# Router logits computed expert-major in 32-column blocks on TensorE and turned back to token-major by a VectorE block transpose

A Trainium2 kernel in raw Bass, reviewed for correctness before it was run.

## The reference

~~~python
import numpy as np
import jax
import jax.numpy as jnp
def _softmax(x, axis=-1):
    return jax.nn.softmax(x, axis=axis)
def _gelu(x):
    return jax.nn.gelu(x, approximate=True)
def _silu(x):
    return jax.nn.silu(x)
def _sigmoid(x):
    return jax.nn.sigmoid(x)
def _layernorm(x, axis=-1, eps=1e-05):
    m = jnp.mean(x, axis=axis, keepdims=True)
    v = jnp.var(x, axis=axis, keepdims=True)
    return (x - m) / jnp.sqrt(v + eps)
def _scatter_add(tgt, idx, src, axis=0):
    return tgt.at[idx].add(src)
def _segment_sum(src, seg, n):
    return jax.ops.segment_sum(src, seg, n)
kernel_name = 'mk_perceiver_d1_seqx_r4_9c2898'
def setup_inputs(seed: int=0):
    np.random.seed(seed)
    _w = jnp.asarray
    def _rec_inputs():
        import jax
        import jax.numpy as jnp
        _rk = jax.random.key(seed)
        x = -0.000125 + 0.9999 * jax.random.normal(jax.random.fold_in(_rk, 1), (16, 64, 1024), jnp.float32)
        _lenS = 64 - jax.random.randint(jax.random.fold_in(_rk, 7), (16,), 0, max(1, 64 // 4) + 1, jnp.int32)
        _lenS2 = 1024 - jax.random.randint(jax.random.fold_in(_rk, 8), (16,), 0, max(1, 1024 // 4) + 1, jnp.int32)
        _ctx_4096P = jax.random.normal(jax.random.fold_in(_rk, 11), (16, 16, 1024), jnp.float32)
        _ctx_4096c = jax.random.dirichlet(jax.random.fold_in(_rk, 511), 0.3 * jnp.ones((16,), jnp.float32), (16, 1024))
        _ctx_4096t = jnp.einsum('bsk,bkd->bsd', _ctx_4096c, _ctx_4096P)
        _ctx_4096t = _ctx_4096t * jax.lax.rsqrt(jnp.mean(jnp.square(_ctx_4096t)) + 1e-12) * 0.953939
        ctx_4096 = -5.72187e-05 + 0.999849 * (_ctx_4096t + 0.3 * jax.random.normal(jax.random.fold_in(_rk, 611), (16, 1024, 1024), jnp.float32))
        return (x, ctx_4096)
    x, ctx_4096 = _rec_inputs()
    def _L0_xattn_setup():
        import jax, jax.numpy as jnp
        import numpy as np
        QMIN = 0.0
        QMAX = 255.0
        def fake_quant(x, scale, zp):
            s = scale.reshape(())
            z = zp.reshape(())
            q = jnp.clip(jnp.round(x / s + z), QMIN, QMAX)
            return (q - z) * s
        key = jax.random.key(seed)
        k1, k2 = jax.random.split(key)
        B, M, K, N = (4, 512, 1024, 1024)
        x1 = jax.random.normal(k1, (B, M, K), dtype=jnp.float32)
        x2 = jax.random.normal(k2, (B, K, N), dtype=jnp.float32)
        x1_scale = jnp.full((1,), 8.0 / 255.0, dtype=jnp.float32)
        x1_zp = jnp.full((1,), 128.0, dtype=jnp.float32)
        x2_scale = jnp.full((1,), 8.0 / 255.0, dtype=jnp.float32)
        x2_zp = jnp.full((1,), 128.0, dtype=jnp.float32)
        return {'x1': x1, 'x2': x2, 'x1_scale': x1_scale, 'x1_zp': x1_zp, 'x2_scale': x2_scale, 'x2_zp': x2_zp}
    _L0_xattn_all = _L0_xattn_setup()
    _L0_xattn_in = {k: v for k, v in _L0_xattn_all.items() if k in ('x1_scale', 'x1_zp', 'x2_scale', 'x2_zp')}
    del _L0_xattn_all
    def _L0_attn_setup():
        import math
        import jax, jax.numpy as jnp
        import numpy as np
        NUM_HEADS = 32
        HIDDEN = 1024
        HEAD_DIM = HIDDEN // NUM_HEADS
        NEG_INF = -1e+30
        def _alibi_slopes(n: int) -> jnp.ndarray:
            cp2 = 2 ** math.floor(math.log2(n))
            base = 2.0 ** (-2.0 ** (-(math.log2(cp2) - 3)))
            slopes = base ** np.arange(1, cp2 + 1, dtype=np.float64)
            if cp2 != n:
                extra_base = 2.0 ** (-2.0 ** (-(math.log2(2 * cp2) - 3)))
                rem = min(cp2, n - cp2)
                extra = extra_base ** np.arange(1, 1 + 2 * rem, 2, dtype=np.float64)
                slopes = np.concatenate([slopes, extra])
            return jnp.asarray(slopes, dtype=jnp.float32)
        key = jax.random.key(seed)
        k1, k2, k3 = jax.random.split(key, 3)
        B, S = (2, 512)
        hidden_states = jax.random.normal(k1, (B, S, HIDDEN), dtype=jnp.float32)
        Wqkv = jax.random.normal(k2, (HIDDEN, NUM_HEADS * HEAD_DIM + 2 * HEAD_DIM), dtype=jnp.float32) * 0.02
        Wo = jax.random.normal(k3, (HIDDEN, HIDDEN), dtype=jnp.float32) * 0.02
        return {'hidden_states': hidden_states, 'Wqkv': Wqkv, 'Wo': Wo}
    _L0_attn_all = _L0_attn_setup()
    _L0_attn_in = {k: v for k, v in _L0_attn_all.items() if k in ('Wqkv', 'Wo')}
    del _L0_attn_all
    def _L0_ffn_setup():
        import jax, jax.numpy as jnp
        import numpy as np
        @jax.custom_vjp
        def ste_sign(w):
            return jnp.sign(w)
        def _ste_fwd(w):
            return (jnp.sign(w), w)
        def _ste_bwd(w, g):
            mask = ((w > -1) & (w < 1)).astype(g.dtype)
            return (g * mask,)
        ste_sign.defvjp(_ste_fwd, _ste_bwd)
        key = jax.random.key(seed)
        k = jax.random.split(key, 6)
        B, S, H, O, E = (4, 512, 1024, 1024, 8)
        return {'x': jax.random.normal(k[0], (B, S, H), dtype=jnp.float32), 'weight': jax.random.normal(k[1], (O, H), dtype=jnp.float32) * 0.02, 'bias': jax.random.normal(k[2], (O,), dtype=jnp.float32) * 0.02, 'gate_w': jax.random.normal(k[3], (E, H), dtype=jnp.float32) * 0.02, 'in_channel_scale': jax.random.normal(k[4], (E, H), dtype=jnp.float32), 'out_channel_scale': jax.random.normal(k[5], (E, O), dtype=jnp.float32)}
    _L0_ffn_all = _L0_ffn_setup()
    _L0_ffn_in = {k: v for k, v in _L0_ffn_all.items() if k in ('weight', 'bias', 'gate_w', 'in_channel_scale', 'out_channel_scale')}
    del _L0_ffn_all
    return {'x': x, 'ctx_4096': ctx_4096, 'L0_xattn_x1_scale': _L0_xattn_in['x1_scale'], 'L0_xattn_x1_zp': _L0_xattn_in['x1_zp'], 'L0_xattn_x2_scale': _L0_xattn_in['x2_scale'], 'L0_xattn_x2_zp': _L0_xattn_in['x2_zp'], 'L0_attn_Wqkv': _L0_attn_in['Wqkv'], 'L0_attn_Wo': _L0_attn_in['Wo'], 'L0_ffn_weight': _L0_ffn_in['weight'], 'L0_ffn_bias': _L0_ffn_in['bias'], 'L0_ffn_gate_w': _L0_ffn_in['gate_w'], 'L0_ffn_in_channel_scale': _L0_ffn_in['in_channel_scale'], 'L0_ffn_out_channel_scale': _L0_ffn_in['out_channel_scale']}
def reference(x, ctx_4096, L0_xattn_x1_scale, L0_xattn_x1_zp, L0_xattn_x2_scale, L0_xattn_x2_zp, L0_attn_Wqkv, L0_attn_Wo, L0_ffn_weight, L0_ffn_bias, L0_ffn_gate_w, L0_ffn_in_channel_scale, L0_ffn_out_channel_scale):
    import jax
    import jax.numpy as jnp
    def _L0_xattn_ref(x1, x2, x1_scale, x1_zp, x2_scale, x2_zp):
        import jax, jax.numpy as jnp
        import numpy as np
        QMIN = 0.0
        QMAX = 255.0
        def fake_quant(x, scale, zp):
            s = scale.reshape(())
            z = zp.reshape(())
            q = jnp.clip(jnp.round(x / s + z), QMIN, QMAX)
            return (q - z) * s
        q1 = fake_quant(x1, x1_scale, x1_zp)
        q2 = fake_quant(x2, x2_scale, x2_zp)
        return jnp.matmul(q1, q2)
    def _L0_attn_ref(hidden_states, Wqkv, Wo):
        import math
        import jax, jax.numpy as jnp
        import numpy as np
        NUM_HEADS = 32
        HIDDEN = 1024
        HEAD_DIM = HIDDEN // NUM_HEADS
        NEG_INF = -1e+30
        def _alibi_slopes(n: int) -> jnp.ndarray:
            cp2 = 2 ** math.floor(math.log2(n))
            base = 2.0 ** (-2.0 ** (-(math.log2(cp2) - 3)))
            slopes = base ** np.arange(1, cp2 + 1, dtype=np.float64)
            if cp2 != n:
                extra_base = 2.0 ** (-2.0 ** (-(math.log2(2 * cp2) - 3)))
                rem = min(cp2, n - cp2)
                extra = extra_base ** np.arange(1, 1 + 2 * rem, 2, dtype=np.float64)
                slopes = np.concatenate([slopes, extra])
            return jnp.asarray(slopes, dtype=jnp.float32)
        B, S, H = hidden_states.shape
        nH, d = (NUM_HEADS, HEAD_DIM)
        scale = d ** (-0.5)
        qkv = hidden_states @ Wqkv
        q = qkv[..., :nH * d].reshape(B, S, nH, d)
        k = qkv[..., nH * d:nH * d + d]
        v = qkv[..., nH * d + d:]
        scores = jnp.einsum('bqhd,bkd->bhqk', q, k) * scale
        pos_q = jnp.arange(S)[:, None]
        pos_k = jnp.arange(S)[None, :]
        slopes = _alibi_slopes(nH)
        alibi = slopes[:, None, None] * (pos_k - pos_q).astype(jnp.float32)
        causal = pos_k <= pos_q
        scores = jnp.where(causal[None, None], scores + alibi[None], NEG_INF)
        probs = jax.nn.softmax(scores, axis=-1)
        attn = jnp.einsum('bhqk,bkd->bqhd', probs, v).reshape(B, S, H)
        return attn @ Wo
    def _L0_ffn_ref(x, weight, bias, gate_w, in_channel_scale, out_channel_scale):
        import jax, jax.numpy as jnp
        import numpy as np
        @jax.custom_vjp
        def ste_sign(w):
            return jnp.sign(w)
        def _ste_fwd(w):
            return (jnp.sign(w), w)
        def _ste_bwd(w, g):
            mask = ((w > -1) & (w < 1)).astype(g.dtype)
            return (g * mask,)
        ste_sign.defvjp(_ste_fwd, _ste_bwd)
        B, S, H = x.shape
        xf = x.reshape(-1, H)
        router_logits = xf @ gate_w.T
        routing = jax.nn.softmax(router_logits.astype(jnp.float32), axis=1).astype(x.dtype)
        in_scale = routing @ in_channel_scale
        out_scale = routing @ out_channel_scale
        wb = ste_sign(weight)
        out = xf * in_scale @ wb.T * out_scale + bias
        return out.reshape(B, S, -1)
    x = x + _L0_xattn_ref(_layernorm(x, axis=-1), ctx_4096, L0_xattn_x1_scale, L0_xattn_x1_zp, L0_xattn_x2_scale, L0_xattn_x2_zp)
    x = x + _L0_attn_ref(_layernorm(x, axis=-1), L0_attn_Wqkv, L0_attn_Wo)
    x = x + _L0_ffn_ref(_layernorm(x, axis=-1), L0_ffn_weight, L0_ffn_bias, L0_ffn_gate_w, L0_ffn_in_channel_scale, L0_ffn_out_channel_scale)
    return x
_drawn_inputs = setup_inputs
def setup_inputs(seed=0):
    import zlib
    import numpy as np
    out = dict(_drawn_inputs(seed))
    spreads = {}
    factors = {'L0_attn_Wqkv': 8.0, 'L0_attn_Wo': 8.0, 'L0_ffn_bias': 64.0}
    for name, (base, spread) in spreads.items():
        noise = np.random.default_rng([zlib.crc32(name.encode()), seed]).standard_normal(out[name].shape)
        drawn = base * np.exp(spread * noise) if base else spread * noise
        out[name] = jnp.asarray(drawn.astype(out[name].dtype))
    for name, factor in factors.items():
        out[name] = (out[name] * factor).astype(out[name].dtype)
    return out
~~~

## The kernel before

This version passed the check below.

Parts that the change does not touch are left out, as marked.

~~~python
from contextlib import ExitStack
import numpy as np
import concourse.bass as bass
from concourse import mybir
F32 = mybir.dt.float32
F16 = mybir.dt.float16
BF16 = mybir.dt.bfloat16
U8 = mybir.dt.uint8
FP8 = mybir.dt.float8e4
I16 = mybir.dt.int16
I32 = mybir.dt.int32
ALU = mybir.AluOpType
ACT = mybir.ActivationFunctionType
AX = mybir.AxisListType
P = 128
B, S, H = 16, 64, 1024
TILES = B * S // P
NH, D = 32, 32
NQKV = NH * D + 2 * D
KT = H // P
E = 8
HALF = 512
EPS = 1e-5
NEG_INF = -1e30
SCALE = float(D) ** -0.5
C_W, C_LN, C_ATT, C_XS = 256.0, 1024.0, 16.0, 16.0
ITEMS = 8
RING = 4
BRING = 6
XBUFS = 4
BASE = 1024.0
BASE_PAIR = float(np.array([0x64006400], np.uint32).view(np.float32)[0])
def alibi_table():
    base = 2.0 ** (-2.0 ** (-(np.log2(NH) - 3)))
    slopes = (base ** np.arange(1, NH + 1, dtype=np.float64)).astype(np.float32)
    pos = np.arange(S, dtype=np.float32)
    d = pos[None, :] - pos[:, None]
    t = slopes.reshape(2, 2, 2, 2, 2).transpose(2, 0, 3, 1, 4).reshape(2, 1, NH // 2, 1) * d[None, :, None, :]
    t = np.where(d[None, :, None, :] <= 0, t, np.float32(NEG_INF))
    return np.ascontiguousarray(t.reshape(P, NH // 2 * S).astype(np.float32))
class Step:
    def __init__(self, i):
        self.i = i
        self.next = i + 1 < TILES
    def is_step(self, *steps):
        return self.i in steps
    def use(self, name):
        return TURNS[name, self.i - (name not in ("T10", "T11", "Tk")) + 2 * (name == "T0")]
    def bank(self, name):
        return self.use(name) % 2
    def turn(self, name):
        return self.use(name) // 2
def turns():
    def of(t, names):
        return [(n, t) for n in names.split()]
    uses = of(0, "T0") + of(1, "T0") + of(0, "T10 T11 Tk PT00 PT01") + of(1, "T10 T11")
    uses += of(0, "O0") + of(1, "Tk") + of(0, "PT10 PT11 O1")
    uses += of(1, "PT00 PT01 O0 PT10 PT11 O1")
    uses += of(0, "T20 T21 rl rT is0 is1")
    for i in range(2, TILES + 1):
        if i > 2:
            uses += of(i - 1, "PT00 PT01 O0 PT10 PT11 O1")
        uses += of(i, "T10 T11 Tk") if i < TILES else []
        uses += of(i - 1, "T20 T21 rl rT is0 is1")
    return {use: n for n, use in enumerate(uses)}
TURNS = turns()
class Chain:
    def __init__(self, e, sem):
        self.e, self.sem, self.n = e, sem, 0
    def link(self, ins):
        ins.then_inc(self.sem, 1)
        self.n += 1
        self.e.wait_ge(self.sem, self.n)
def run_steps(entry, step_0, step_1, opening, burst, tail):
    entry()
    step_0(Step(0))
    step_1(Step(1), Step(2))
    burst(Step(2))
    for i in range(3, TILES):
        opening(Step(i))
        burst(Step(i))
    tail(Step(TILES), Step(TILES + 1))
def at_least(e, sem, value):
    if value > 0:
        e.wait_ge(sem, value)
def build(nc, x, context, wqkv, wo, w_t, bias, quant_in, small_in, scales_in, alibi, out):
    ctx = ExitStack()
    with ctx:
        def sb(name, shape, dt):
            return ctx.enter_context(nc.sbuf_tensor(name, shape, dt))
        def sem(name):
            return ctx.enter_context(nc.semaphore(name))
        Wqkv = [sb(f"Wqkv_{p}", [P, KT, NQKV], F16) for p in ("hi", "lo")]
        Wo_hl = sb("Wo", [P, 2, KT, H], F16)
        Wo = [Wo_hl[:, p] for p in range(2)]
        sgn = sb("sgn", [P, KT, H], FP8)
        under_wo = Wo_hl[:, :, :, :].rearrange("p a k n -> p (a k n)").bitcast(F32)
        under_sgn = sgn[:, :, :].rearrange("p k n -> p (k n)").bitcast(F32)
        wqkv_raw = [under_wo[:, k * NQKV:(k + 1) * NQKV] for k in range(KT - 1)] + [under_sgn[:, 0:NQKV]]
        alibi_sb = sb("alibi_sb", [P, NH // 2 * S], F32)
        bias_sb = sb("bias_sb", [P, H], F32)
        small_sb = sb("small_sb", [P, 4 + KT * E], F32)
        gate_sb = small_sb[:, 4:].rearrange("p (k e) -> p k e", e=E)
        sign_sb, lower_sb, pair_sb = small_sb[0:4 * E, 0:1], small_sb[0:4 * E, 1:2], small_sb[:, 2:4]
        scales = sb("scales", [4 * E, 2, H], F16)
        insc, outsc = scales[:, 0, :], scales[:, 1, :]
        ident = sb("ident", [P, P], F32)
        ident_h = sb("ident_h", [P, P], F16)
        zfrac = sb("zfrac", [P, 3, S], BF16)
        zflag = sb("zflag", [P, 1], I32)
        consts = sb("consts", [P, 2], F32)
        quant = sb("quant", [P, 4], F32)
        (qS1, qZ1, qS2, qZ2) = (quant[:, k:k + 1] for k in range(4))
        qpar = sb("qpar", [P, 10], F32)
        (qR1, qR2, qZi, qF, qZ2s, qS12, qC, qKf, qT1, qT2) = (qpar[:, k:k + 1] for k in range(10))
        zi32 = sb("zi32", [P, 1], I32)
        ring = sb("ring", [P, RING, 2 * H], F32)
        b16 = sb("b16", [P, BRING, 2, H], F16)
        b8 = b16[:, :, :, :].rearrange("p c k n -> p c (k n)").bitcast(U8)\
            .rearrange("p c (n two) -> p c n two", two=2)[:, :, :, 0]
        bfill = b16[:, :, :, :].rearrange("p c k n -> p (c k n)").bitcast(F32)
        X = [sb(f"X{k}", [P, H], F32) for k in range(XBUFS)]
        XL = sb("XL", [P, H], F32)
        a16 = sb("a16", [P, H], F16)
        aq = a16[:, :].bitcast(I16)
        aT = sb("aT", [P, KT, P], F16)
        T16 = [sb(f"T16_{p}", [P, KT, P], F16) for p in ("hi", "lo")]
        XS = [sb(f"XS_{p}", [P, KT, P], F16) for p in ("hi", "lo")]
        ln2T = sb("ln2T", [P, KT, P], F32)
        attT = [sb(f"attT_{p}", [P, KT, P], F16) for p in ("hi", "lo")]
        k_sb = sb("k_sb", [P, P], F32)
        qT = [sb(f"qT_{p}", [P, 2, KT, S], F16) for p in ("hi", "lo")]
        kbd = [sb(f"kbd_{p}", [P, 2, 2 * S], F16) for p in ("hi", "lo")]
        vbd = [[sb(f"vbd{k}_{p}", [P, 2, 2 * D], F16) for p in ("hi", "lo")] for k in range(2)]
        Pr = sb("Pr", [P, 2, NH // 2 * S], F32)
        PT = [sb(f"PT_{p}", [P, 2, HALF], F16) for p in ("hi", "lo")]
        tok = sb("tok", [P, H], F32)
        st = [sb(f"st{k}", [P, 2, 6], F32) for k in range(3)]
        small = sb("small", [P, 21], F32)
        mv = [small[:, 2 * k:2 * k + 2] for k in range(3)]
        rstd = [small[:, 6 + 2 * k:8 + 2 * k] for k in range(3)]
        rowsum = small[:, 15:17]
        rs = small[:, 17:21]
        mx = sb("mx", [P, 2, 16], F32)
        rt = sb("rt", [P, 4 * E], F32)
        rstack = sb("rstack", [P, 4, E], F16)
        rT = sb("rT", [4 * E, P], F16)
        C = ctx.enter_context(nc.psum_tensor("C", [P, 2, HALF], F32))
        T = ctx.enter_context(nc.psum_tensor("T", [P, 2, HALF], F32))
        R = ctx.enter_context(nc.psum_tensor("R", [P, 4, HALF], F32))
        s_quant = sem("s_quant")
        s_const = sem("s_const")
        s_alibi = sem("s_alibi")
        s_bias = sem("s_bias")
        s_warm = sem("s_warm")
        s_ld = [sem(f"s_ld{k}") for k in range(RING)]
        s_rf = [sem(f"s_rf{k}") for k in range(RING)]
        s_lw = [sem(f"s_lw{k}") for k in range(KT)]
        s_x = [sem(f"s_x{k}") for k in range(2)]
        s_scales = sem("s_scales")
        s_out = sem("s_out")
        s_init = sem("s_init")
        s_prep = sem("s_prep")
        s_whi = sem("s_whi")
        s_wlo = sem("s_wlo")
        s_fill = sem("s_fill")
        s_ctx = sem("s_ctx")
        s_st = [sem(f"s_st{k}") for k in range(3)]
        s_rstd = [sem(f"s_rstd{k}") for k in range(3)]
        s_a = sem("s_a")
        s_row = sem("s_row")
        s_xc = sem("s_xc")
        s_T0 = sem("s_T0")
        s_aT = sem("s_aT")
        s_x1 = sem("s_x1sum")
        s_xl1 = sem("s_xl1")
        s_T1 = sem("s_T1")
        s_t1hi = sem("s_t1hi")
        s_kv = sem("s_kv")
        s_qT = sem("s_qT")
        s_k = sem("s_k")
        s_vhi = sem("s_vhi")
        s_v = sem("s_v")
        s_Tk = sem("s_Tk")
        s_khi = sem("s_khi")
        s_qhi = sem("s_qhi")
        s_qlo = sem("s_qlo")
        s_sc = sem("s_sc")
        s_stt = sem("s_stt")
        s_mx = sem("s_mx")
        s_sub = [sem(f"s_sub{b}") for b in range(2)]
        s_exp = sem("s_exp")
        s_PT = sem("s_PT")
        s_pthi = sem("s_pthi")
        s_pv = sem("s_pv")
        s_rcp = sem("s_rcp")
        s_nrm = sem("s_nrm")
        s_ohi = sem("s_ohi")
# ... lines 199 to 203 left out
        s_rl = sem("s_rl")
        s_nmx = sem("s_nmx")
        s_rexp = sem("s_rexp")
        s_rst = sem("s_rst")
# ... lines 208 to 217 left out
        s_end = sem("s_end")
        s_free = [sem(f"s_free{k}") for k in range(2)]
        s_dve = sem("s_dve")
        s_step = sem("s_step")
# ... lines 222 to 259 left out
        last_sums = (R[:, 2, :], C[:, 0, 0:HALF // 2], C[:, 1, 0:HALF // 2])
        last_cols = (slice(0, HALF), slice(HALF, 3 * HALF // 2), slice(3 * HALF // 2, H))
        last_rows = (slice(0, 2), slice(2, 4), slice(4, KT))
        def last_scales(c):
            return R[:, 3, :] if c == 2 else T[:, Step(TILES).bank(f"is{c}"), 0:HALF // 2]
        block = ctx.enter_context(nc.Block())
        @block.sync
        def _(e):
# ... lines 268 to 282 left out
            def loads(t):
# ... lines 284 to 291 left out
                if t == 0:
                    for k in range(2):
                        e.dma_start(scales_raw[k], scales_in[:, k, :]).then_inc(s_scales, 16)
                    e.dma_start(small_sb[:, :], small_in).then_inc(s_const, 16)
                load_context(t, 6, 2)
                if t > 3:
# ... lines 298 to 313 left out
            e.wait_ge(s_y, (TILES - 1) * 2)
            store(TILES - 2, slice(0, H))
            for n in range(2):
                e.wait_ge(s_y, (TILES - 1) * 2 + n + 1)
# ... lines 318 to 323 left out
        def _(e):
            chain = Chain(e, s_pool)
            link = chain.link
            e.memset(rs[:, 3:4], 0.0).then_inc(s_warm, 1)
            e.memset(bfill[:, BRING * H // 2:], BASE_PAIR).then_inc(s_fill, 1)
            for m in (ident, ident_h):
# ... lines 330 to 354 left out
            def total(t, n):
                cols, x_t = slice(n * HALF, (n + 1) * HALF), X[t % XBUFS]
                e.wait_ge(s_fe, t * 2 + n + 1)
                if n == 0:
# ... lines 359 to 434 left out
        def _(e):
# ... lines 436 to 513 left out
            def t2_copy(s, c):
                m = s.i - 1
                e.wait_ge(s_T2, m * 2 + c + 1)
                hi_part(ln2T[:, 4 * c:4 * c + 4, :].rearrange("p k t -> p (k t)"),
                        T[:, s.bank(f"T2{c}"), :], 1.0, s_free[s.bank(f"T2{c}")])
            def q_hi(s, c):
                e.wait_ge(s_qT, s.i * 2 + c + 1)
# ... lines 521 to 533 left out
            def t0_copy(s):
# ... lines 535 to 537 left out
                e.activation(aT[:, :, :].rearrange("p k t -> p (k t)"), T[:, bank, :].bitcast(F16),
                             ACT.Identity).then_inc(s_free[bank], 1)
            def router_exp(s):
                m = s.i - 1
                e.wait_ge(s_nmx, m + 1)
                e.activation(rt[:, E:2 * E], rt[:, 0:E], ACT.Exp, bias=rs[:, 0:1]).then_inc(s_rexp, 1)
            def rt_copy(s):
                m = s.i - 1
                e.wait_ge(s_rT, m + 1)
                at_least(e, s_os, m)
                hi_part(rT[:, :], T[0:4 * E, s.bank("rT"), :].bitcast(F16)[:, 0:P], 1.0,
                        s_free[s.bank("rT")])
            def xs_hi(s, c):
                m = s.i - 1
                e.wait_ge(s_xs, m * 2 + c + 1)
                if c == 0:
                    at_least(e, s_ffn, m * 2)
                hi_part(XS[0][:, 4 * c:4 * c + 4, :], ln2T[:, 4 * c:4 * c + 4, :], 1.0, s_xshi)
            e.dma_start(X[0][:, :], x_v[0]).then_inc(s_x[0], 16)
            e.wait_ge(s_warm, 1)
            e.wait_ge(s_fill, 2)
            e.activation(rs[:, 2:3], rs[:, 3:4], ACT.Identity)
            e.wait_ge(s_prep, 1)
            def entry():
# ... lines 562 to 697 left out
            def tail(s, last):
# ... lines 699 to 713 left out
                for c, rows in enumerate(last_rows):
                    e.wait_ge(s_xs, t * 2 + c + 1)
                    hi_part(XS[0][:, rows, :], ln2T[:, rows, :], 1.0, s_xshi)
                outscale_copy(last)
            run_steps(entry, step_0, step_1, opening, burst, tail)
        @block.vector
        def _(e):
# ... lines 721 to 734 left out
            link(e.reciprocal(qR1, qS1))
            link(e.tensor_scalar(zi32[:, :], qZ1, 0.0, 255.0, ALU.max, ALU.min))
            link(e.tensor_copy(qZi, zi32[:, :]))
            link(e.tensor_tensor(qF, qZi, qZ1, ALU.subtract))
# ... lines 739 to 786 left out
            def norm0_quant(t):
                link(e.tensor_scalar(aq, aq, 0.0, 255.0, ALU.max, ALU.min))
                at_least(e, s_xc, t)
                e.tensor_scalar(a16[:, :], aq, qZi, None, ALU.subtract, ALU.add,
# ... lines 791 to 810 left out
            def t1_lo(s, c):
                bank = s.bank(f"T1{c}")
                e.wait_ge(s_t1hi, s.i * 2 + c + 1)
                sl = slice(4 * c, 4 * c + 4)
                lo_part(T16[1][:, sl, :].rearrange("p k t -> p (k t)"), T[:, bank, :],
                        T16[0][:, sl, :].rearrange("p k t -> p (k t)"), C_LN, s_free[bank])
            def v_lo(s):
                e.wait_ge(s_vhi, s.i + 1)
                hi, lo = vbd[s.i % 2]
                for b in range(2):
                    for h in range(2):
                        at = (slice(h * S, (h + 1) * S), b, slice(h * D, (h + 1) * D))
                        last = e.scalar_tensor_tensor(lo[at], C[b * S:(b + 1) * S, 0, D:2 * D],
                                                      1.0 / (C_W * C_LN), hi[at],
                                                      ALU.mult, ALU.subtract)
                last.then_inc(s_v, 1)
# ... lines 827 to 830 left out
            def k_lo(s):
                bank = s.bank("Tk")
                e.wait_ge(s_khi, s.i + 1)
                for j in range(2):
                    at = (slice(None), slice(None), slice(j * S, (j + 1) * S))
                    last = e.scalar_tensor_tensor(kbd[1][at], T[:, bank, 0:P]
                                                  .rearrange("p (b k) -> p b k", b=2),
                                                  pair_sb[:, j:j + 1], kbd[0][at],
                                                  ALU.mult, ALU.subtract)
                last.then_inc(s_free[bank], 1)
            def scores_in(t, h, b):
                e.wait_ge(s_sc, t * 2 + h + 1)
                if piece(t, h, b) == 0:
                    e.wait_ge(s_alibi, 16)
                at_least(e, s_PT, piece(t - 1, h, b) + 1)
                rows, bias_rows = (r.rearrange("p (r c) -> p r c", r=2)
                                   for r in (heads(h, b), alibi_sb[:, h * HALF:(h + 1) * HALF]))
                e.scalar_tensor_tensor(rows, scores_to(t, h)[:, :, b * 256:(b + 1) * 256], SCALE, bias_rows,
                                       ALU.mult, ALU.add).then_inc(s_stt, 1)
            def row_max(t, h, b):
                e.wait_ge(s_stt, piece(t, h, b) + 1)
                e.tensor_reduce(of_heads(h, b), by_head(h, b), AX.X, ALU.max).then_inc(s_mx, 1)
            def row_sum(t, h, b):
                e.wait_ge(s_exp, piece(t, h, b) + 1)
                link(e.tensor_reduce(of_heads(h, b), by_head(h, b), AX.X, ALU.add))
                e.reciprocal(of_heads(h, b), of_heads(h, b)).then_inc(s_rcp, 1)
            def pt_lo(s, h, b):
                bank = s.bank(f"PT{h}{b}")
                e.wait_ge(s_pthi, piece(s.i - 1, h, b) + 1)
                lo_part(PT[1][:, b, :], T[:, bank, :], PT[0][:, b, :], 1.0, s_free[bank])
            def o_lo(s, h):
                bank = s.bank(f"O{h}")
                e.wait_ge(s_ohi, (s.i - 1) * 2 + h + 1)
                for b in range(2):
                    last = e.scalar_tensor_tensor(
                        attT_half(1, h)[:, b, :, :],
                        T[:, bank, b * 256:(b + 1) * 256].rearrange("p (g t) -> p g t", t=S),
                        C_ATT, attT_half(0, h)[:, b, :, :], ALU.mult, ALU.subtract)
                last.then_inc(s_free[bank], 1)
            def x2(s, n):
                m = s.i - 1
                x_m = X[m % XBUFS]
                e.wait_ge(s_wo, m * 2 + n + 1)
                cols = slice(n * HALF, (n + 1) * HALF)
                e.scalar_tensor_tensor(x_m[:, cols], project_to(m, n), 1.0 / (C_W * C_ATT), x_m[:, cols],
                                       ALU.mult, ALU.add).then_inc(s_x2, 1)
                e.wait_ge(s_x2, m * 2 + n + 1)
                if n == 0:
                    half_stats(2, x_m, 0)
                else:
                    stats(2, x_m, (1,))
            def last_norm2(m):
                e.wait_ge(s_T1, TILES * 2)
                e.wait_ge(s_rstd[2], m + 1)
                for n in range(2):
                    cols = slice(n * HALF, (n + 1) * HALF)
                    e.tensor_scalar(tok[:, cols], X[m % XBUFS][:, cols], mv[2][:, 0:1],
                                    rstd[2][:, 1:2], ALU.subtract, ALU.mult).then_inc(s_xl2, 1)
            def norm2(s):
                m = s.i - 1
                at_least(e, s_y, (s.i - 1) * 2)
                norm(2, m, XL, X[m % XBUFS], lambda ins: ins.then_inc(s_xl2, 1))
            def router_max(s):
                m, bank = s.i - 1, s.bank("rl")
                e.wait_ge(s_rl, m + 1)
                e.tensor_copy(rt[:, 0:E], T[:, bank, 0:E]).then_inc(s_free[bank], 1)
                e.wait_ge(s_free[bank], s.turn("rl") + 1)
                e.tensor_reduce(rs[:, 0:1], rt[:, 0:E], AX.X, ALU.max, negate=True).then_inc(s_nmx, 1)
            def router_probs(s):
                m = s.i - 1
                e.wait_ge(s_rexp, m + 1)
                link(e.tensor_reduce(rs[:, 1:2], rt[:, E:2 * E], AX.X, ALU.add))
                link(e.reciprocal(rs[:, 2:3], rs[:, 1:2]))
                link(e.tensor_scalar(rt[:, 2 * E:3 * E], rt[:, E:2 * E], rs[:, 2:3], None, ALU.mult))
                at_least(e, s_rT, m)
                r2 = rt[:, 2 * E:3 * E].unsqueeze(1).broadcast_to([P, 2, E])
                link(e.tensor_copy(rstack[:, 0:2, :], r2))
                e.tensor_tensor(rstack[:, 2:4, :], r2, rstack[:, 0:2, :], ALU.subtract)\
                    .then_inc(s_rst, 1)
            def xs(s, c):
                m, bank, sl = s.i - 1, s.bank(f"is{c}"), slice(4 * c, 4 * c + 4)
                e.wait_ge(s_is, m * 2 + c + 1)
                rows = ln2T[:, sl, :].rearrange("p k t -> p (k t)")
                e.scalar_tensor_tensor(rows, T[:, bank, :], C_XS, rows, ALU.mult, ALU.mult)\
                    .then_inc(s_xs, 1)
            def xs_lo(s, c):
                m, bank, sl = s.i - 1, s.bank(f"is{c}"), slice(4 * c, 4 * c + 4)
                e.wait_ge(s_xshi, m * 2 + c + 1)
                lo_part(XS[1][:, sl, :], ln2T[:, sl, :], XS[0][:, sl, :], 1.0, s_free[bank])
            def result(s, n):
                t = s.i - 2
                cols = slice(n * HALF, (n + 1) * HALF)
                e.wait_ge(s_ose, t + 1)
                e.wait_ge(s_ffn, t * 2 + n + 1)
                e.scalar_tensor_tensor(XL[:, cols], ffn_to(t, n), 1.0 / C_XS, XL[:, cols],
                                       ALU.mult, ALU.mult).then_inc(s_fe, 1)
            def last_xs(c):
                e.wait_ge(s_is, (TILES - 1) * 2 + c + 1)
                rows = ln2T[:, last_rows[c], :].rearrange("p k t -> p (k t)")
                e.scalar_tensor_tensor(rows, last_scales(c), C_XS, rows, ALU.mult, ALU.mult)                    .then_inc(s_xs, 1)
            def last_xs_lo(c):
                e.wait_ge(s_xshi, (TILES - 1) * 2 + c + 1)
                rows = last_rows[c]
                lo_part(XS[1][:, rows, :], ln2T[:, rows, :], XS[0][:, rows, :], 1.0, s_xslo)
            def last_result(n):
                cols = last_cols[n]
                e.wait_ge(s_ose, TILES)
                e.wait_ge(s_ffn, (TILES - 1) * 2 + n + 1)
                e.scalar_tensor_tensor(XL[:, cols], last_sums[n], 1.0 / C_XS, XL[:, cols],
                                       ALU.mult, ALU.mult).then_inc(s_fe, 1)
            def softmax_in(t, h):
                scores_in(t, h, 0)
                scores_in(t, h, 1)
                row_max(t, h, 0)
                if t > 1:
                    subtract_max(e, t, h, 0)
                row_max(t, h, 1)
            def entry():
                stats0(0)
                norm0_rows(0)
                norm0_quant(0)
# ... lines 952 to 1100 left out
        def _(e):
# ... lines 1102 to 1108 left out
            def bank_for(s, name):
                bank = s.bank(name)
                at_least(e, s_free[bank], s.turn(name))
                return bank
            def emptied(s, name):
                e.wait_ge(s_free[s.bank(name)], s.turn(name) + 1)
            def split_product(dst, lhs, rhs, first, last):
                e.matmul(dst, lhs[0], rhs[0], start=first, stop=False)
                e.matmul(dst, lhs[0], rhs[1], start=False, stop=False)
                return e.matmul(dst, lhs[1], rhs[0], start=False, stop=last)
            def t0(s):
                bank = bank_for(s, "T0")
                e.wait_ge(s_a, s.i + 2)
                for k in range(KT):
                    at = slice(k * P, (k + 1) * P)
                    last = e.transpose(T[:, bank, :].bitcast(F16)[:, at], a16[:, at], ident_h[:, :])
                last.then_inc(s_T0, 1)
            def context(t, pair):
# ... lines 1127 to 1173 left out
            def query(s, n, ks=range(KT)):
# ... lines 1175 to 1180 left out
                for k in ks:
                    rows = [t[:, k, :].rearrange("p (b t) -> p b t", b=2) for t in T16]
                    for g in range(4):
                        dst = query_to(s.i, n).rearrange("p (b g t) -> p g b t", b=2, t=S)[:, g]
                        at = (4 * n + g) * P
                        hi, lo = (w[:, k, at:at + P] for w in Wqkv)
                        e.matmul(dst, hi, rows[0], start=k == 0 and g == 0, stop=False,
                                 skip_group_check=True)
                        e.matmul(dst, hi, rows[1], start=False, stop=False, skip_group_check=True)
                        last = e.matmul(dst, lo, rows[0], start=False, stop=k == KT - 1,
                                        skip_group_check=True)
                if ks[-1] == KT - 1:
                    last.then_inc(s_qT, 1)
# ... lines 1194 to 1196 left out
            def scores(s, h):
# ... lines 1198 to 1204 left out
                for b in range(2):
                    for n in range(2):
                        groups = slice(4 * h + 2 * n, 4 * h + 2 * n + 2)
                        cols = slice((2 * b + n) * P, (2 * b + n + 1) * P)
                        for x, y in ((0, 0), (0, 1), (1, 0)):
                            for r in range(2):
                                rows = slice(64 * r, 64 * r + 64)
                                lhs = qT[x][rows, b, groups, :].rearrange("p g t -> p (g t)")
                                last = e.matmul(scores_to(s.i, h)[:, r, cols], lhs, kbd[y][rows, b, :],
                                                start=x + y == 0, stop=x == 1)
                last.then_inc(s_sc, 1)
            def pt(s, h, b):
                e.wait_ge(s_nrm, piece(s.i - 1, h, b) + 1)
                transposes(s, f"PT{h}{b}", [heads(h, b)[:, n * P:(n + 1) * P] for n in range(4)], s_PT)
            def pv(s, h):
                m, bank = s.i - 1, bank_for(s, f"O{h}")
                e.wait_ge(s_v, m + 1)
                for b in range(2):
                    emptied(s, f"PT{h}{b}")
                    for x, y in ((0, 0), (0, 1), (1, 0)):
                        for r in range(2):
                            last = e.matmul(T[64 * r:64 * r + 64, bank, b * 256:(b + 1) * 256],
                                            vbd[m % 2][x][:, b, :], PT[y][:, b, r * 256:(r + 1) * 256],
                                            start=x + y == 0, stop=x == 1)
                    last.then_inc(s_pv, 1)
            def project(s, n, ks):
                m = s.i - 1
                if k_low(ks):
                    emptied(s, "O0")
                    if m == 0:
                        e.wait_ge(s_qlo, 3 + n)
                    elif m == 1:
                        e.wait_ge(s_stt, piece(1, 0, 1) + 1)
                    else:
                        e.wait_ge(s_ose, m)
                else:
                    emptied(s, "O1")
                for k in ks:
                    if m == 0 and n == 0:
                        e.wait_ge(s_rf[k // 2], weight_uses("wo") + 1)
                    last = split_product(project_to(m, n), [t[:, k, :] for t in attT],
                                         [w[:, k, n * HALF:(n + 1) * HALF] for w in Wo],
                                         k == 0, k == KT - 1)
                if k == KT - 1:
                    last.then_inc(s_wo, 1)
            def t2(s):
                m = s.i - 1
                rows = tok if m == TILES - 1 else XL
                e.wait_ge(s_xl2, m + 1)
                for c in range(2):
                    if c == 1 and m == TILES - 1:
                        e.wait_ge(s_xl2, m + 2)
                    transposes(s, f"T2{c}", [rows[:, k * P:(k + 1) * P] for k in range(4 * c, 4 * c + 4)],
                               s_T2)
            def router(s):
                bank = bank_for(s, "rl")
                emptied(s, "T20")
                for k in range(KT):
                    if k == KT // 2:
                        emptied(s, "T21")
                    last = e.matmul(T[:, bank, 0:E], ln2T[:, k, :], gate_sb[:, k, :],
                                    start=k == 0, stop=k == KT - 1)
                last.then_inc(s_rl, 1)
            def router_t(s):
                bank = bank_for(s, "rT")
                e.wait_ge(s_rst, s.i)
                e.transpose(T[0:4 * E, bank, :].bitcast(F16)[:, 0:P],
                            rstack[:, :, :].rearrange("p a e -> p (a e)"), ident_h[:, :])\
                    .then_inc(s_rT, 1)
            def inscale(s, c):
                bank = bank_for(s, f"is{c}")
                if c == 0:
                    emptied(s, "rT")
                    if s.is_step(1):
                        e.wait_ge(s_prep, 3)
                for k in range(4):
                    at = (4 * c + k) * P
                    last = e.matmul(T[:, bank, k * P:(k + 1) * P], insc[:, at:at + P], rT[:, :],
                                    start=True, stop=True)
                last.then_inc(s_is, 1)
            def outscale(s, n):
                if s.i <= TILES:
                    emptied(Step(s.i - 1), f"is{n}")
                if s.is_step(2):
                    e.wait_ge(s_x2, 3 + n)
                elif s.i <= TILES:
                    e.wait_ge(s_stt, piece(s.i - 1, 1, 1) + 1)
                elif n == 0:
                    e.wait_ge(s_x2, TILES * 2)
                ins = e.matmul(R[:, n, :], rT[:, :], outsc[:, n * HALF:(n + 1) * HALF],
                               start=True, stop=True)
                if n == 1:
                    ins.then_inc(s_os, 1)
            def ffn(s, n, ks):
                if s.is_step(2) and n == 0 and k_low(ks):
                    e.wait_ge(s_stt, piece(1, 1, 1) + 1)
                if n == 0 and s.i <= TILES:
                    emptied(Step(s.i - 1), "is0" if ks[0] < KT // 2 else "is1")
                if s.i == TILES and n == 0:
                    e.wait_ge(s_v, TILES)
                for k in ks:
                    for part in range(2):
                        last = e.matmul(ffn_to(s.i - 2, n), XS[part][:, k, :],
                                        sgn[:, k, n * HALF:(n + 1) * HALF],
                                        start=k == 0 and part == 0, stop=k == KT - 1 and part == 1)
                if k == KT - 1:
                    last.then_inc(s_ffn, 1)
            def last_inscale(s, c):
                if c < 2:
                    bank_for(s, f"is{c}")
                if c == 0:
                    emptied(s, "rT")
                rows = last_rows[c]
                for k in range(rows.start, rows.stop):
                    at = (k - rows.start) * P
                    last = e.matmul(last_scales(c)[:, at:at + P], insc[:, k * P:(k + 1) * P],
                                    rT[:, :], start=True, stop=True)
                last.then_inc(s_is, 1)
            def last_ffn(n, chunks):
# ... lines 1324 to 1430 left out
                t2(s)
                query(s, 0, high[1:])
                router(s)
                query(s, 1, low[:1])
                scores(s, 0)
                query(s, 1, low[1:])
                router_t(s)
                query(s, 1, high[:1])
                inscale(s, 0)
                inscale(s, 1)
                query(s, 1, high[1:])
                if s.next:
                    context(s.i + 1, 0)
                    context(s.i + 1, 1)
                else:
                    ffn(Step(TILES), 0, low[:2])
                scores(s, 1)
            def tail(s, last):
                ffn(s, 0, low[2:])
                pt(s, 0, 0)
                ffn(s, 0, high[:1])
                pt(s, 0, 1)
                ffn(s, 0, high[1:])
                outscale(s, 0)
                outscale(s, 1)
                ffn(s, 1, low[:1])
                pv(s, 0)
                ffn(s, 1, low[1:])
                project(s, 0, low)
                pt(s, 1, 0)
                pt(s, 1, 1)
                project(s, 1, low)
                pv(s, 1)
                ffn(s, 1, high[:2])
                project(s, 0, high)
                project(s, 1, high)
                ffn(s, 1, high[2:3])
                t2(s)
                router(s)
                ffn(s, 1, high[3:])
                router_t(s)
                for c in range(3):
                    last_inscale(s, c)
                outscale(last, 0)
                outscale(last, 1)
                for n in range(3):
                    last_ffn(n, [0])
                for n in range(3):
                    last_ffn(n, [1, 2])
            run_steps(entry, step_0, step_1, opening, burst, tail)
_INS = ["x", "ctx_4096", "L0_attn_Wqkv", "L0_attn_Wo", "L0_ffn_weight", "L0_ffn_bias"]
_SCALARS = ["L0_xattn_x1_scale", "L0_xattn_x1_zp", "L0_xattn_x2_scale", "L0_xattn_x2_zp"]
def small_table(gate_w):
    t = np.zeros((P, 4 + KT * E), np.float32)
    rows = np.arange(P)
    lower = rows[:4 * E] // E % 2
    t[:4 * E, 0] = 1 - 2 * lower
    t[:4 * E, 1] = lower
    t[:, 2] = rows // D % 2 == 0
    t[:, 3] = rows // D % 2 == 1
    t[:, 4:] = gate_w.T.reshape(KT, P, E).transpose(1, 0, 2).reshape(P, KT * E)
    return t
def kernel(**inputs):
    import concourse.bacc as bacc
    from concourse.bass_utils import run_bass_kernel_spmd
    arrays = {n: np.asarray(inputs[n]) for n in _INS}
    arrays["L0_ffn_weight"] = arrays["L0_ffn_weight"].T
    quant = np.concatenate([np.asarray(inputs[n]).reshape(1) for n in _SCALARS])
    arrays["quant_in"] = np.tile(quant[None, :], (P, 1))
    arrays["small_in"] = small_table(np.asarray(inputs["L0_ffn_gate_w"]))
    scales = [np.asarray(inputs[n]) for n in ("L0_ffn_in_channel_scale", "L0_ffn_out_channel_scale")]
    arrays["scales_in"] = np.tile(np.stack(scales, axis=1), (4, 1, 1))
    arrays["alibi"] = alibi_table()
    arrays = {n: np.ascontiguousarray(a) for n, a in arrays.items()}
    nc = bacc.Bacc("TRN2", target_bir_lowering=False, num_devices=1)
    args = [nc.dram_tensor(n, a.shape, mybir.dt.from_np(a.dtype), kind="ExternalInput").ap()
            for n, a in arrays.items()]
    out = nc.dram_tensor("out", (B, S, H), F32, kind="ExternalOutput").ap()
    build(nc, *args, out)
    r = run_bass_kernel_spmd(nc, [arrays], core_ids=[0])
    return r.results[0]["out"]
~~~

## The change

The router product is turned round: the gate matrix, padded from 8 to 32 columns, becomes the stationary operand, and the tokens stream past it in four blocks of 32. Each block lands in its own 32-partition quadrant of one PSUM bank, so the fp32 matmuls are small and fall on separate column tiles. VectorE's 32x32 block transpose then evacuates the bank into `rl`, which puts the logits back as one token per partition for the softmax. The host table `small_table` gains the zero padding that the wider gate needs.

~~~diff
--- before.py
+++ after.py
@@ -24,8 +24,9 @@
 NEG_INF = -1e30
 SCALE = float(D) ** -0.5
 C_W, C_LN, C_ATT, C_XS = 256.0, 1024.0, 16.0, 16.0
 ITEMS = 8
+BLOCK = 32
 RING = 4
 BRING = 6
 XBUFS = 4
 BASE = 1024.0
@@ -98,10 +99,10 @@
         under_sgn = sgn[:, :, :].rearrange("p k n -> p (k n)").bitcast(F32)
         wqkv_raw = [under_wo[:, k * NQKV:(k + 1) * NQKV] for k in range(KT - 1)] + [under_sgn[:, 0:NQKV]]
         alibi_sb = sb("alibi_sb", [P, NH // 2 * S], F32)
         bias_sb = sb("bias_sb", [P, H], F32)
-        small_sb = sb("small_sb", [P, 4 + KT * E], F32)
-        gate_sb = small_sb[:, 4:].rearrange("p (k e) -> p k e", e=E)
+        small_sb = sb("small_sb", [P, 4 + KT * BLOCK], F32)
+        gate_sb = small_sb[:, 4:].rearrange("p (k e) -> p k e", e=BLOCK)
         sign_sb, lower_sb, pair_sb = small_sb[0:4 * E, 0:1], small_sb[0:4 * E, 1:2], small_sb[:, 2:4]
         scales = sb("scales", [4 * E, 2, H], F16)
         insc, outsc = scales[:, 0, :], scales[:, 1, :]
         ident = sb("ident", [P, P], F32)
@@ -141,8 +142,9 @@
         rstd = [small[:, 6 + 2 * k:8 + 2 * k] for k in range(3)]
         rowsum = small[:, 15:17]
         rs = small[:, 17:21]
         mx = sb("mx", [P, 2, 16], F32)
+        rl = sb("rl", [P, BLOCK], F32)
         rt = sb("rt", [P, 4 * E], F32)
         rstack = sb("rstack", [P, 4, E], F16)
         rT = sb("rT", [4 * E, P], F16)
         C = ctx.enter_context(nc.psum_tensor("C", [P, 2, HALF], F32))
@@ -892,11 +894,11 @@
                 norm(2, m, XL, X[m % XBUFS], lambda ins: ins.then_inc(s_xl2, 1))
             def router_max(s):
                 m, bank = s.i - 1, s.bank("rl")
                 e.wait_ge(s_rl, m + 1)
-                e.tensor_copy(rt[:, 0:E], T[:, bank, 0:E]).then_inc(s_free[bank], 1)
+                e.transpose(rl[:, :], T[:, bank, 0:BLOCK]).then_inc(s_free[bank], 1)
                 e.wait_ge(s_free[bank], s.turn("rl") + 1)
-                e.tensor_reduce(rs[:, 0:1], rt[:, 0:E], AX.X, ALU.max, negate=True).then_inc(s_nmx, 1)
+                e.tensor_reduce(rs[:, 0:1], rl[:, 0:E], AX.X, ALU.max, negate=True).then_inc(s_nmx, 1)
             def router_probs(s):
                 m = s.i - 1
                 e.wait_ge(s_rexp, m + 1)
                 link(e.tensor_reduce(rs[:, 1:2], rt[:, E:2 * E], AX.X, ALU.add))
@@ -1261,10 +1263,12 @@
                 emptied(s, "T20")
                 for k in range(KT):
                     if k == KT // 2:
                         emptied(s, "T21")
-                    last = e.matmul(T[:, bank, 0:E], ln2T[:, k, :], gate_sb[:, k, :],
-                                    start=k == 0, stop=k == KT - 1)
+                    for j in range(P // BLOCK):
+                        at = slice(j * BLOCK, (j + 1) * BLOCK)
+                        last = e.matmul(T[at, bank, 0:BLOCK], gate_sb[:, k, :], ln2T[:, k, at],
+                                        start=k == 0, stop=k == KT - 1)
                 last.then_inc(s_rl, 1)
             def router_t(s):
                 bank = bank_for(s, "rT")
                 e.wait_ge(s_rst, s.i)
@@ -1480,16 +1484,18 @@
             run_steps(entry, step_0, step_1, opening, burst, tail)
 _INS = ["x", "ctx_4096", "L0_attn_Wqkv", "L0_attn_Wo", "L0_ffn_weight", "L0_ffn_bias"]
 _SCALARS = ["L0_xattn_x1_scale", "L0_xattn_x1_zp", "L0_xattn_x2_scale", "L0_xattn_x2_zp"]
 def small_table(gate_w):
-    t = np.zeros((P, 4 + KT * E), np.float32)
+    t = np.zeros((P, 4 + KT * BLOCK), np.float32)
     rows = np.arange(P)
     lower = rows[:4 * E] // E % 2
     t[:4 * E, 0] = 1 - 2 * lower
     t[:4 * E, 1] = lower
     t[:, 2] = rows // D % 2 == 0
     t[:, 3] = rows // D % 2 == 1
-    t[:, 4:] = gate_w.T.reshape(KT, P, E).transpose(1, 0, 2).reshape(P, KT * E)
+    gate = np.zeros((P, KT, BLOCK), np.float32)
+    gate[:, :, :E] = gate_w.T.reshape(KT, P, E).transpose(1, 0, 2)
+    t[:, 4:] = gate.reshape(P, KT * BLOCK)
     return t
 def kernel(**inputs):
     import concourse.bacc as bacc
     from concourse.bass_utils import run_bass_kernel_spmd
~~~

## The check

The check is the build for the chip, then a run in the instruction-level simulator with its race detector on. The run must end, and the outputs must be finite and agree with the reference within bounds. The ways it can end:

A. it passes
B. a data race: two accesses to the same memory (SBUF, PSUM or DRAM) that nothing orders, a PSUM bank conflict among them
C. a semaphore race: a wait that different increments can meet, or an increment or clear that is not ordered with a wait and can change what the wait sees
D. deadlock or hang: instructions wait on each other for ever, whether the build finds the cycle, the simulator stops, or the run times out
E. NaN or inf turns up in an output or on the way
F. wrong values: finite, but they differ from the reference by more than the check allows
G. a read of memory that was never written or still holds another tile's data, or an access out of bounds
H. the build refuses the kernel: no space, an operand or instruction that the hardware rules do not allow, or a check of the builder such as low-precision accumulation
I. the chip stops the program with an error

## The review, before the run

**Logits buffer, from writer to reader (least trusted).** Before the change, `router_max` wrote the logits with `e.tensor_copy(rt[:, 0:E], T[:, bank, 0:E])`. Two instructions read them: the VectorE `tensor_reduce`, and ScalarE's `router_exp`.

After the change the evacuation is `e.transpose(rl[:, :], T[:, bank, 0:BLOCK])`, and the reduce follows it to `rl[:, 0:E]`. No hunk touches `router_exp`. It still reads `e.activation(rt[:, E:2 * E], rt[:, 0:E], ACT.Exp, bias=rs[:, 0:1])`.

The visible writers of `rt` are now `router_exp` itself (columns 8..15) and `router_probs` (columns 16..23). Nothing visible writes columns 0..7. The omitted lines are unchanged, and the old code had no need of a second writer there.

At the first router pass, `s_nmx` reaches 1 and ScalarE reads eight columns of SBUF that no instruction has written. The simulator holds NaN there. Exp of NaN would then run through `rs[:, 1:2]`, the reciprocal, `rstack`, `rT`, both channel scales and the output. If the bytes were finite, the probabilities would still be unrelated to the logits. The semaphores do not help: `e.wait_ge(s_nmx, m + 1)` orders ScalarE after the reduce, but the data sits in another tensor.

**Index mapping of the transpose: sound.** Block j writes `T[32j+e, bank, c]`, the logit of expert e for token 32j+c. A transpose within 32x32 blocks gives `rl[32j+c, e]`, so `rl[:, 0:E]` is token-major. Columns 8..31 are exact zeros from the padding and are excluded from the maximum.

**Matmul shapes: sound.** The stationary operand `gate_sb[:, k, :]` is [128, 32] and the moving operand `ln2T[:, k, at]` is [128, 32]. The output is 32 partitions starting at 0, 32, 64 or 96, all legal column tiles.

**PSUM accumulation: sound.** Four groups are open in one bank, each in its own quadrant. The Trainium skill's PSUM page says a starting matmul clears written-bits per bank and quadrant, so `start=k == 0` for block j leaves the other three alone. `pv` already interleaves groups on different partition halves of a bank.

**Counts: unchanged.** `last.then_inc(s_rl, 1)` fires once per step, on the 32nd matmul (k=7, j=3). TensorE completes matmuls in order. The transpose raises `s_free[bank]` once, as the copy did, so the `TURNS` arithmetic holds.

**Reuse of `rl`: safe.** Only VectorE touches it. The reduce waits on `s_free[bank]` at `s.turn("rl") + 1`, which orders it after the transpose. The next step's transpose comes after `router_probs` has waited on `s_rexp`, which follows the reduce through `s_nmx`.

**Host table: sound.** `gate` is (128, 8, 32) and fills 256 columns after the first four. `small_sb` has 4 + 256 columns, and the single DMA matches. The `sign_sb`, `lower_sb` and `pair_sb` columns do not move.

**SBUF space: tight.** The listed tensors come to about 211.7 KB per partition before the change. The wider table adds 768 bytes and `rl` adds 128, giving about 212.6 KB against about 208 KiB usable. With 32-byte padding the total is about 212,800, so it should build, with little margin.

**VectorE transpose from PSUM.** It takes fp32, 128 partitions by 32 columns, with both dimensions multiples of 32. It has one PSUM input and an SBUF output. A refusal at build is possible but unlikely.

The failure should be caught at the first `router_exp`. It is a read of never-written `rt[:, 0:E]`, and a report worded as NaN is the close alternative.

Chances: A 0.02, B 0.01, C 0.01, D 0.01, E 0.41, F 0.03, G 0.46, H 0.04, I 0.01.

Forecast: G

## The result

The version read memory that it had not written, or went out of bounds.

~~~text
RuntimeError: Attempt to read data for sbuf tensor rt (id: 57) accessed memory that's uninitialized
~~~

## The repair

A later version passed the same check. Against the failing version:

~~~diff
--- before.py
+++ after.py
@@ -536,19 +536,19 @@
             def t0_copy(s):
                 bank = s.bank("T0")
                 e.wait_ge(s_T0, s.i + 2)
                 at_least(e, s_ctx, s.i * 4 + 4)
                 e.activation(aT[:, :, :].rearrange("p k t -> p (k t)"), T[:, bank, :].bitcast(F16),
                              ACT.Identity).then_inc(s_free[bank], 1)
             def router_exp(s):
                 m = s.i - 1
                 e.wait_ge(s_nmx, m + 1)
-                e.activation(rt[:, E:2 * E], rt[:, 0:E], ACT.Exp, bias=rs[:, 0:1]).then_inc(s_rexp, 1)
+                e.activation(rt[:, E:2 * E], rl[:, 0:E], ACT.Exp, bias=rs[:, 0:1]).then_inc(s_rexp, 1)
             def rt_copy(s):
                 m = s.i - 1
                 e.wait_ge(s_rT, m + 1)
                 at_least(e, s_os, m)
                 hi_part(rT[:, :], T[0:4 * E, s.bank("rT"), :].bitcast(F16)[:, 0:P], 1.0,
                         s_free[s.bank("rT")])
             def xs_hi(s, c):
                 m = s.i - 1
                 e.wait_ge(s_xs, m * 2 + c + 1)
~~~

## Why

**The fault.** The change gave the logits a new home and moved only one of their two readers.

In the passing version, `router_max` filled `rt` columns 0 to 7 with `e.tensor_copy(rt[:, 0:E], T[:, bank, 0:E])`. VectorE's `tensor_reduce` and ScalarE's `router_exp` both read those columns.

The change replaced the writer with `e.transpose(rl[:, :], T[:, bank, 0:BLOCK])` and pointed the reduce at `rl[:, 0:E]`. `router_exp` lies outside every hunk and kept its old source: `e.activation(rt[:, E:2 * E], rt[:, 0:E], ACT.Exp, bias=rs[:, 0:1])`.

After the change no line shown writes `rt[:, 0:E]`. `router_exp` writes columns 8 to 15. `router_probs` writes columns 16 to 23 through `rt[:, 2 * E:3 * E]`.

**How the message comes about.**
1. On the first router pass, m is 0. TensorE finishes the blocked logits and raises `s_rl` to 1.
2. VectorE transposes the bank into `rl`. The reduce writes the negated row maximum to `rs[:, 0:1]` and raises `s_nmx` to 1.
3. ScalarE passes `e.wait_ge(s_nmx, m + 1)` and reads `rt[:, 0:E]`, eight columns that nothing has filled.
4. The simulator stops: "Attempt to read data for sbuf tensor rt (id: 57) accessed memory that's uninitialized".

The message names the tensor but neither the columns nor the instruction. The other visible reads of `rt` are in `router_probs`. They read columns 8 to 15 after `s_rexp`, and columns 16 to 23 after a linked write, so both ranges are written first. The read in `router_exp` is the only visible one without a writer.

**Why the semaphores did not help.** The wait is met properly and orders ScalarE after the reduce. It orders an engine after an event; it does not check that the event concerns the bytes read next.

**The repair.** One token changes: `router_exp` now reads `rl[:, 0:E]`. This is a cure and not a silencing. `rl` holds this step's logits, one token per partition, and the bias is the negated maximum of those same columns. Clearing `rt` at the start would also have stopped the message, but the softmax would then have ignored the logits.

No new wait was needed:
- The reduce runs after the transpose, through `e.wait_ge(s_free[bank], s.turn("rl") + 1)`. `s_nmx` comes from the reduce, so the wait in `router_exp` covers the write of `rl` as well.
- The other direction is covered by `e.wait_ge(s_rexp, m + 1)` in `router_probs`. It holds VectorE until the Exp has finished reading, before a later step's transpose writes `rl` again.

**What had nothing to do with it.** The four-block matmul, the padded gate table, the wider `small_sb` and the VectorE transpose are unchanged between the failing version and the repaired one. The repaired version passed the build, the race detector and the comparison, which clears them for this check.

**What the evidence does not settle.** The failing run stopped at this read, so it shows nothing of what would have followed. No run shows whether the new layout is faster.

## On a chip

Yes, by the code: the Exp is a legal instruction, and a chip would apply it to whatever bytes `rt[:, 0:E]` happened to hold, the same stale columns on every step, so the routing would not follow the logits. The output would be wrong, and it might not be finite if the leftover bytes were large or NaN. No run on a chip is shown.

## The review in hindsight

The review named the cause and the right letter. The deciding step was to list every reader of the old location instead of stopping at the lines in the diff: "No hunk touches `router_exp`. It still reads" the old columns. Listing the visible writers of `rt` by column then showed that 0 to 7 had lost their only one.

The choice of letter was less firm than the diagnosis, with G at 0.46 and E at 0.41. The review also followed NaN through the reciprocal, `rstack` and `rT` to the output. That did not happen, because the simulator refused the read itself.

Its checks of the block mapping, the per-quadrant accumulation, the counts, the host table and the SBUF space agree with the repaired version passing with those lines unchanged. Its line that only VectorE touches `rl` was true of the failing version. In the repaired one ScalarE reads `rl` too, and the same wait on `s_rexp` keeps that safe.

## What to carry to other kernels

When a change moves a value to a new buffer, search for every reader of the old buffer in all the engine programs, including those that no hunk touches. For the old buffer, list by column range who still writes and who still reads; a range with a reader and no writer is the fault. A semaphore wait that still counts correctly does not show that the data it once guarded is still in that place.
